# A change to a kernel

A Trainium2 kernel in raw Bass. Each change is traced through the code before it is run; then its result is given, and at the end why.

## The inputs

The reference program's inputs, by name, type and shape:

~~~text
x: float32 [3125, 256]
src: int32 [53125]
dst: int32 [53125]
edge_attr_10: float32 [53125, 10]
edge_attr_4: float32 [53125, 4]
edge_weight: float32 [53125]
L0_gnn_w_00_0: float32 [64, 64]
L0_gnn_w_11_0: float32 [64, 64]
L0_gnn_w_01_1: float32 [64, 64]
L0_gnn_w_10_1: float32 [64, 64]
L0_gnn_fc_w1: float32 [10, 64]
L0_gnn_fc_w2: float32 [64, 1]
L1_gnn_W1: float32 [512, 512]
L1_gnn_b1: float32 [512]
L1_gnn_W2: float32 [512, 256]
L1_gnn_b2: float32 [256]
L2_gnn_W: float32 [256, 256]
L2_gnn_att_src: float32 [8, 32]
L2_gnn_att_dst: float32 [8, 32]
L2_gnn_bias: float32 [256]
L2_gnn_ln_gamma: float32 [256]
L2_gnn_ln_beta: float32 [256]
L3_gnn_epsilon: float32 [1, 1]
L3_gnn_w1: float32 [512, 256]
L3_gnn_b1: float32 [512]
L3_gnn_g1: float32 [512]
L3_gnn_beta1: float32 [512]
L3_gnn_w2: float32 [256, 512]
L3_gnn_b2: float32 [256]
L3_gnn_g2: float32 [256]
L3_gnn_beta2: float32 [256]
~~~

## The kernel

This version passes the check below. Parts that the changes do not touch are left out, as marked.

~~~python
from contextlib import ExitStack
import numpy as np
import concourse.bass as bass
import concourse.mybir as mybir
F32 = mybir.dt.float32
I32 = mybir.dt.int32
ALU = mybir.AluOpType
ACT = mybir.ActivationFunctionType
AX = mybir.AxisListType
DVE_ONLY = (mybir.EngineType.DVE,)
PE_ONLY = (mybir.EngineType.PE,)
SP_ONLY = (mybir.EngineType.SP,)
P = 128
N, D = 3125, 256
E = 53125
NW = -(-N // P)
LAST = N - (NW - 1) * P
U = 8
NT = 440
assert NT % U == 0 and NT * P >= E + NW * (P - 1)
ER = 125
EC = E // ER
MUL = 64
HID = 512
HEADS, CH = 8, 32
# ... lines 26 to 29 left out
REC = 7
SRC, DST, EWT, COEF = 0, 1, 2, 3
# ... lines 32 to 38 left out
def wait_at_least(eng, sem, value):
    if not isinstance(value, int) or value > 0:
        eng.wait_ge(sem, value)
def wait_alone(eng, sem, value, waited):
    if not isinstance(value, int) or value > 0:
        eng.wait_ge(sem, value)
        eng.sem_inc(waited, 1)
# ... lines 46 to 62 left out
def lagged(n, lag):
    return not isinstance(n, int) or n >= lag
class Chain:
    def __init__(self, eng, sem, at=0):
        self.eng, self.sem, self.at = eng, sem, at
    def link(self, ins):
        ins.then_inc(self.sem, 1)
        self.at = self.at + 1
        self.eng.wait_ge(self.sem, self.at)
def one(ap):
    return ap.rearrange("p a f -> p (a f)")
def gnn_kernel(nc, x, src, dst, attr10, attr4, ew, w00, w11, w01, w10, fc1, fc2, W1, b1, W2, b2,
               gW, att_s, att_d, gbias, ggam, gbet, eps3, w1, b31, g1, be1, w2, b32, g2, be2, out):
    with ExitStack() as ctx:
        def sb(name, shape, dt=F32):
            return ctx.enter_context(nc.sbuf_tensor(name, shape, dt))
        def sem(name):
            return ctx.enter_context(nc.semaphore(name))
# ... lines 81 to 83 left out
        tab2 = nc.dram_tensor("tab2", (N, D + HEADS), F32, kind="Internal").ap()
# ... lines 85 to 87 left out
        accf = sb("acc", [P, NW * HID + 8 * HID])
        acc0 = accf[:, 0:NW * ACCW].rearrange("p (w f) -> p w f", f=ACCW)
        acc = accf[:, 0:NW * HID].rearrange("p (w f) -> p w f", f=HID)
        wbig = accf[:, NW * HID:]
        big = sb("big", [P, NW * HID])
        ring = sb("ring", [P, U, HID])
        rec = sb("rec", [P, NT, REC])
        wp = sb("wp", [P, NT + 1])
        w128 = wp[:, 1:]
        plan = sb("plan", [P, NT + 2 * U], I32)
        first = plan[0:1, 0:NT]
        win = plan[32:33, :]
# ... lines 100 to 103 left out
        oh = sb("oh", [P, U, P])
        ohk = sb("ohk", [P, 2, 4, P])
        stage = sb("stage", [P, 2, ACCW])
        turned = sb("turned", [P, 2, A0])
        ident = sb("ident", [P, P])
        iota_n = sb("iota_n", [P, P])
# ... lines 110 to 118 left out
        wts = sb("wts", [P, 5 * D + 16])
        rows = ring[:, 2:5, :].rearrange("p u f -> p (u f)")
        ps = ctx.enter_context(nc.psum_tensor("ps", [P, 8, 512], F32))
# ... lines 122 to 143 left out
        cnt = accf[0:ER, o:o + NW + 1]; o += NW + 1
# ... lines 145 to 162 left out
        waited = sem("waited")
        s_in = sem("a_inputs"); s_fc = sem("a_radial_weights"); s_set = sem("a_set"); s_w0 = sem("l0_weights")
        s_p = sem("a_pool"); s_blk = sem("b_block"); s_blkT = sem("b_turned"); s_cpT = sem("b_turned_kept")
# ... lines 166 to 394 left out
        s_g = [sem(f"gathered_{u}") for u in range(U)]
# ... lines 396 to 399 left out
        def gather_rows(pool, table, width, s_free, pas, g0, s_rec=None):
# ... lines 401 to 414 left out
        def window_values(eng_only, n, lag):
            _, v = nc.values_load_multi_w_load_instructions(
                win[0:1, bass.ds(n + (U - lag), U)], engines=eng_only, min_val=0, max_val=NW - 1,
                skip_runtime_bounds_check_because="the plan clamps the window")
# ... lines 419 to 425 left out
        s_rec, s_co, s_c0, s_oh, s_o0, s_ohk, s_mm, s_acc = sems(
            "e0", "records", "coef", "coef0", "onehot", "scaled0", "scaled", "products", "added")
        pas = 0
        g0 = 16 * (NT // U) * pas
        ohc = big[:, 0:4 * 4 * P].rearrange("p (b k n) -> p b k n", b=4, k=4)
        with nc.Block() as block:
            @block.sync
            def _(sp):
                with sp.Fori(0, NT // U) as it:
                    _, v = nc.values_load_multi_w_load_instructions(
                        first[0:1, bass.ds(it * U, U)], engines=SP_ONLY, min_val=0, max_val=E,
                        skip_runtime_bounds_check_because="the plan clamps the first edge")
# ... lines 438 to 459 left out
            def _(dve):
                state = {}
                def add(m, u):
                    dve.wait_ge(s_mm, m + 1)
                    wait_at_least(dve, s_acc, m)
                    a = one(acc0[:, bass.ds(state["w"][(u + 3) % U], 1), 0:A0 + 1])
                    p = ps[:, 2 * (u % 4):2 * (u % 4) + 2, :].rearrange("p b f -> p (b f)")[:, 0:A0 + 1]
                    dve.tensor_tensor(a, a, p, ALU.add).then_inc(s_acc, 1)
# ... lines 468 to 503 left out
        s_cp, s_tp, s_tk, s_mm, s_x, s_deg = sems("p0", "sums_kept", "turned", "turned_kept", "products", "added", "degree")
# ... lines 505 to 507 left out
                def step(w, u, i):
                    wait_at_least(act, s_tp, w - 1)
                    act.activation(stage[:, u, 0:A0], one(acc0[:, bass.ds(w, 1), 0:A0]), ACT.Copy).then_inc(s_cp, 1)
# ... lines 511 to 552 left out
        s_wd, s_h, s_t, s_tk, s_mm, s_uk, s_vk, s_st = sems(
# ... lines 554 to 562 left out
                def step(w, u, i):
                    sp.wait_ge(s_uk, w + 1)
                    store_rows(sp, tab1, w, ring[:, u, :], s_st[u])
# ... lines 566 to 577 left out
                def step(w, u, i):
                    dve.wait_ge(s_t, w + 1)
                    wait_at_least(dve, s_mm, w - 1)
                    dve.tensor_copy(turned[:, u, 0:D], ps[:, u, 0:D]).then_inc(s_tk, 1)
                    dve.wait_ge(s_mm, w + 1)
                    dve.tensor_tensor(one(V[:, bass.ds(w, 1), :]), ps[:, 4 + u, :], b1r, ALU.add).then_inc(s_vk, 1)
# ... lines 584 to 592 left out
                def step(w, u, i):
                    wait_at_least(act, s_t, w - 1)
                    act.activation(stage[:, u, 0:D], one(xs[:, bass.ds(w, 1), :]), ACT.Relu,
                                   bias=nbias[:, bass.ds(w, 1)], scale=rstd[:, bass.ds(w, 1)]).then_inc(s_h, 1)
                    if not isinstance(w, int) or w >= 1:
                        keep(w - 1, 1 - u, i - 1 + u)
# ... lines 599 to 621 left out
        s_oh, s_t, s_tk, s_x, s_za, s_z, s_q, s_acc = sems(
            "e1", "onehot", "turned", "turned_kept", "expanded", "hidden_sum", "hidden",
            "products", "added")
        pas = 1
        g0 = 16 * (NT // U) * pas
        with nc.Block() as block:
# ... lines 628 to 636 left out
                def step(n, u, it):
                    act.wait_ge(s_t, n + 1)
                    wait_at_least(act, s_x, n - 1)
                    act.activation(ohk[:, u % 2, 0, :], ps[:, u % 2, 0:P], ACT.Copy).then_inc(s_tk, 1)
                    if lagged(n, 1):
                        relu(n - 1, (u - 1) % U)
# ... lines 643 to 645 left out
            def _(dve):
                state = {}
# ... lines 648 to 652 left out
                def add(m, u):
                    dve.wait_ge(s_q, m + 1)
                    wait_at_least(dve, s_acc, m)
                    a = one(acc[:, bass.ds(state["w"][(u + 3) % U], 1), 0:HID])
                    dve.tensor_tensor(a, a, ps[:, 4 + u % 2, :], ALU.add).then_inc(s_acc, 1)
# ... lines 658 to 673 left out
            def _(pe):
                state = {}
# ... lines 676 to 695 left out
        s_cp, s_tp, s_tk, s_mm, s_t1, s_x = sems("p1", "sums_kept", "turned", "turned_kept", "products", "biased", "added")
        with nc.Block() as block:
# ... lines 698 to 703 left out
                def step(w, u, i):
                    wait_at_least(act, s_tp, w - 1)
                    act.activation(stage[:, u, 0:HID], one(acc[:, bass.ds(w, 1), 0:HID]), ACT.Copy).then_inc(s_cp, 1)
                over_windows(act, step)
            @block.tensor
            def _(pe):
                def step(w, u, i):
# ... lines 711 to 716 left out
                    wait_at_least(pe, s_t1, w - 1)
# ... lines 718 to 720 left out
                    last.then_inc(s_mm, 1)
                over_windows(pe, step)
            @block.vector
            def _(dve):
                dve.wait_ge(s_w, 64)
                def step(w, u, i):
                    dve.wait_ge(s_tp, w + 1)
                    wait_at_least(dve, s_mm, w - 1)
                    dve.tensor_copy(turned[:, u, 0:HID], ps[:, u, :]).then_inc(s_tk, 1)
                    dve.wait_ge(s_mm, w + 1)
                    dve.scalar_tensor_tensor(ring[:, 0, 0:D], b2r, deg[:, bass.ds(w, 1)], ps[:, 4 + u, 0:D],
                                             ALU.mult, ALU.add).then_inc(s_t1, 1)
                    dve.wait_ge(s_t1, w + 1)
                    xw = one(xs[:, bass.ds(w, 1), :])
                    dve.scalar_tensor_tensor(xw, ring[:, 0, 0:D], rdeg[:, bass.ds(w, 1)], xw,
                                             ALU.mult, ALU.add).then_inc(s_x, 1)
                over_windows(dve, step)
                dve.wait_ge(s_x, NW)
        GA = D + 2 * HEADS
        gWa = wts[:, 0:2 * GA].rearrange("p (k f) -> p k f", k=2)
        attr_ = rows[:, 0:2 * D].rearrange("p (s f) -> p s f", s=2)
        h2 = big[:, 0:NW * GA].rearrange("p (w f) -> p w f", f=GA)
        fin = sb("fin", [P, NW, HEADS])
        sm = sb("sm", [P, NW, HEADS])
        nm = 2
        s_wa, s_ch, s_h, s_t, s_tk, s_mm, s_vk, s_st = sems(
            "n2", "scores_weights", "chain", "rows", "turned", "turned_kept", "products",
            "rows_kept", "stored")
        with nc.Block() as block:
# ... lines 750 to 754 left out
                def step(w, u, i):
                    sp.wait_ge(s_vk, w + 1)
                    store_rows(sp, tab2, w, one(h2[:, bass.ds(w, 1), 0:D + HEADS]), s_st)
                    store_rows(sp, tab2a, w, one(h2[:, bass.ds(w, 1), D:D + HEADS]), s_st)
# ... lines 759 to 761 left out
            def _(dve):
# ... lines 763 to 771 left out
                def step(w, u, i):
                    dve.wait_ge(s_t, w + 1)
                    wait_at_least(dve, s_mm, w - 1)
                    dve.tensor_copy(turned[:, u, 0:D], ps[:, u, 0:D]).then_inc(s_tk, 1)
                    dve.wait_ge(s_mm, w + 1)
                    dve.tensor_copy(one(h2[:, bass.ds(w, 1), :]), ps[:, 2 + u, 0:GA]).then_inc(s_vk, 1)
# ... lines 778 to 780 left out
            def _(act):
                norm_root(act, nm)
                def step(w, u, i):
                    wait_at_least(act, s_t, w - 1)
                    act.activation(stage[:, u, 0:D], one(xs[:, bass.ds(w, 1), :]), ACT.Relu,
                                   bias=nbias[:, bass.ds(w, 1)], scale=rstd[:, bass.ds(w, 1)]).then_inc(s_h, 1)
                over_windows(act, step)
            @block.gpsimd
            def _(pool):
                accumulate_clear(pool, s_clr, D + HEADS, 2)
            @block.tensor
            def _(pe):
                pe.wait_ge(s_wa, 1)
                def step(w, u, i):
                    pe.wait_ge(s_h, w + 1)
                    wait_at_least(pe, s_tk, w - 1)
                    for k in range(2):
                        last = nc.tensor.transpose(ps[:, u, P * k:P * (k + 1)], stage[:, u, P * k:P * (k + 1)], ident[:, :])
                    last.then_inc(s_t, 1)
                    pe.wait_ge(s_tk, w + 1)
                    wait_at_least(pe, s_vk, w - 1)
                    for k in range(2):
                        last = nc.tensor.matmul(ps[:, 2 + u, 0:GA], turned[:, u, P * k:P * (k + 1)], gWa[:, k, :],
                                                start=(k == 0), stop=(k == 1))
                    last.then_inc(s_mm, 1)
                over_windows(pe, step)
# ... lines 807 to 820 stand in the diff
        lst = small[0:TH, o + 3 * P:o + 4 * P]
# ... lines 822 to 953 stand in the diff
                    ch.link(dve.tensor_tensor(lst[:, 0:P - 1], dT[:, 1:P], dT[:, 0:P - 1], ALU.not_equal))
# ... lines 955 to 1070 stand in the diff
        def heads(ap):
            return ap.rearrange("p w (h c) -> p w h c", c=CH)
        def per_head(ap):
            return ap.rearrange("p w (h o) -> p w h o", o=1).to_broadcast([P, NW, HEADS, CH])
        o2 = acc[:, :, 0:D]
        s_ch, s_s, s_p, s_n = sems("p2", "chain", "self_exponent", "self_weight", "normed")
        with nc.Block() as block:
            @block.sync
            def _(sp):
                for row, src_ in ((gb, gbias), (gg, ggam), (gB, gbet)):
                    sp.dma_start(row, bcast_row(src_, D)).then_inc(s_w, 16)
                sp.wait_ge(s_w, 160)
            @block.scalar
            def _(act):
                act.wait_ge(s_s, 1)
                act.activation(sm[:, :, :], sm[:, :, :], ACT.Exp).then_inc(s_p, 1)
                norm_root(act, 3)
                with act.Fori(0, NW) as w:
                    ow = one(o2[:, bass.ds(w, 1), :])
                    act.activation(ow, ow, ACT.Identity, bias=nbias[:, bass.ds(w, 1)],
                                   scale=rstd[:, bass.ds(w, 1)]).then_inc(s_n, 1)
            @block.vector
            def _(dve):
                ch = Chain(dve, s_ch)
                ch.link(dve.tensor_tensor(sm[:, :, :], h2[:, :, D:D + HEADS], h2[:, :, D + HEADS:GA], ALU.add))
                ch.link(dve.scalar_tensor_tensor(sm[:, :, :], sm[:, :, :], SLOPE, sm[:, :, :], ALU.mult, ALU.max))
                dve.tensor_tensor(sm[:, :, :], sm[:, :, :], fin[:, :, :], ALU.subtract).then_inc(s_s, 1)
                dve.wait_ge(s_p, 1)
                den = acc[:, :, GQ:GQ + HEADS]
                ch.link(dve.tensor_tensor(den, acc[:, :, D:GQ], sm[:, :, :], ALU.add))
# ... lines 1101 to 1119 left out
        with nc.Block() as block:
            @block.sync
            def _(sp):
                sp.dma_start(w1n, w1.rearrange("(r p) f -> p r f", p=P)).then_inc(s_w, 16)
                sp.dma_start(w2n, w2.rearrange("(r p) f -> p r f", p=P)).then_inc(s_w, 16)
                sp.dma_start(epsn[:, :], eps3.to_broadcast([P, 1])).then_inc(s_w, 16)
# ... lines 1126 to 1135 left out
                    dve.wait_ge(s_t, 2 * g + 2)
                    dve.tensor_copy(w2T[:, 2 * g:2 * g + 2, :].rearrange("p k f -> p (k f)"), ps[:, 2 * g + 1, :]).then_inc(s_tk, 1)
                dve.wait_ge(s_tk, 4)
            @block.tensor
            def _(pe):
                pe.wait_ge(s_w, 208)
                for g in range(2):
                    for r in range(4):
                        last = nc.tensor.transpose(ps[:, 2 * g, P * r:P * (r + 1)], w1n[:, r, P * g:P * (g + 1)], ident[:, :])
                    last.then_inc(s_t, 1)
                    for k in range(2):
                        for r in range(2):
                            c = P * (2 * g + k)
                            last = nc.tensor.transpose(ps[:, 2 * g + 1, D * k + P * r:D * k + P * (r + 1)],
                                                       w2n[:, r, c:c + P], ident[:, :])
                    last.then_inc(s_t, 1)
            @block.scalar
            def _(act):
                norm_root(act, nm)
                with act.Fori(0, NW) as w:
                    act.activation(one(hn[:, bass.ds(w, 1), :]), one(xs[:, bass.ds(w, 1), :]), ACT.Relu,
                                   bias=nbias[:, bass.ds(w, 1)], scale=rstd[:, bass.ds(w, 1)]).then_inc(s_h, 1)
            @block.gpsimd
            def _(pool):
                accumulate_clear(pool, s_clr, D, 3)
# ... lines 1161 to 1167 stand in the diff
                gather_rows(pool, tab3, D, s_acc, pas, g0)
            @block.vector
            def _(dve):
                state = {}
                def add(m, u):
                    dve.wait_ge(s_q, m + 1)
                    wait_at_least(dve, s_acc, m)
                    a = one(acc[:, bass.ds(state["w"][(u + 2) % U], 1), 0:D])
                    dve.tensor_tensor(a, a, ps[:, u % 2, 0:D], ALU.add).then_inc(s_acc, 1)
                def step(n, u, it):
                    if u == 0:
                        wait_at_least(dve, s_oh, n)
                        dve.tensor_copy(co[:, :, 0], rec[:, bass.ds(n, U), EWT])
                        local_dst(dve, n, it, pas, s_oh, n)
                        state["w"] = window_values(DVE_ONLY, n, 2)
                    wait_at_least(dve, s_q, n + 1 - U)
                    dve.tensor_scalar(oh[:, u, :], iota_n[:, :], dl[:, u:u + 1], co[:, u, 0:1],
                                      ALU.is_equal, ALU.mult).then_inc(s_oh, 1)
                    if lagged(n, 2):
                        add(n - 2, (u - 2) % U)
                over_tiles(dve, step)
                state["w"] = window_values(DVE_ONLY, NT, 2)
                for k in (2, 1):
                    add(NT - k, U - k)
            @block.tensor
            def _(pe):
                def step(n, u, it):
                    pe.wait_ge(s_oh, n + 1)
                    pe.wait_ge(s_g[u], g0 + 16 + it * 16)
                    wait_at_least(pe, s_acc, n - 1)
                    nc.tensor.matmul(ps[:, u % 2, 0:D], oh[:, u, :], ring[:, u, 0:D], start=True, stop=True).then_inc(s_q, 1)
# ... lines 1199 to 1201 left out
        s_g0, s_t, s_tk, s_mm, s_y = sems("p3", "combined", "turned", "turned_kept", "products", "biased")
        with nc.Block() as block:
            @block.sync
            def _(sp):
                for row, src_ in ((r0, b31), (r1, g1), (r2, be1)):
                    sp.dma_start(row, bcast_row(src_, HID)).then_inc(s_w, 16)
                sp.wait_ge(s_w, 256)
            @block.vector
            def _(dve):
                def biased(w, u):
                    dve.wait_ge(s_mm, w + 1)
# ... lines 1213 to 1216 left out
                def step(w, u, i):
                    wait_at_least(dve, s_t, w - 1)
                    dve.scalar_tensor_tensor(stage[:, u, 0:D], one(hn[:, bass.ds(w, 1), :]), epsn[:, 0:1],
                                             one(acc[:, bass.ds(w, 1), 0:D]), ALU.mult, ALU.add).then_inc(s_g0, 1)
                    if lagged(w, 1):
                        biased(w - 1, 1 - u)
# ... lines 1223 to 1227 left out
            def _(act):
                def step(w, u, i):
                    act.wait_ge(s_t, w + 1)
                    wait_at_least(act, s_mm, w - 1)
                    act.activation(turned[:, u, 0:D], ps[:, u, 0:D], ACT.Copy).then_inc(s_tk, 1)
# ... lines 1233 to 1235 left out
            def _(pe):
                def step(w, u, i):
# ... lines 1238 to 1247 left out
                    last.then_inc(s_mm, 1)
# ... lines 1249 to 1251 left out
        s_n, s_ga, s_be, s_r, s_t, s_tk, s_mm, s_y = sems(
            "q3", "normed", "scaled", "shifted", "relu", "turned", "turned_kept", "products", "biased")
        with nc.Block() as block:
            @block.sync
            def _(sp):
                for row, src_ in ((c0, b32), (c1, g2), (c2, be2)):
                    sp.dma_start(row, bcast_row(src_, D)).then_inc(s_w, 16)
                sp.wait_ge(s_w, 304)
            @block.scalar
            def _(act):
                def norm(w, u):
                    wait_at_least(act, s_t, w - 1)
                    act.activation(stage[:, u, 0:HID], one(y1[:, bass.ds(w, 1), :]), ACT.Identity,
                                   bias=nbias[:, bass.ds(w, 1)], scale=rstd[:, bass.ds(w, 1)]).then_inc(s_n, 1)
# ... lines 1266 to 1268 left out
                def step(w, u, i):
                    norm(w, u)
                    if lagged(w, 1):
                        relu(w - 1, 1 - u)
# ... lines 1273 to 1276 left out
            def _(dve):
                def turn(w, u):
                    dve.wait_ge(s_t, w + 1)
                    wait_at_least(dve, s_mm, w - 1)
                    dve.tensor_copy(turned[:, u, 0:HID], ps[:, u, :]).then_inc(s_tk, 1)
# ... lines 1282 to 1304 left out
            def _(pe):
                def turn(w, u):
                    pe.wait_ge(s_r, w + 1)
                    wait_at_least(pe, s_tk, w - 1)
                    for k in range(4):
                        last = nc.tensor.transpose(ps[:, u, P * k:P * (k + 1)], stage[:, u, P * k:P * (k + 1)], ident[:, :])
                    last.then_inc(s_t, 1)
# ... lines 1312 to 1318 left out
                def step(w, u, i):
                    turn(w, u)
                    if lagged(w, 1):
                        products(w - 1, 1 - u)
# ... lines 1323 to 1325 left out
        with nc.Block() as block:
            @block.scalar
            def _(act):
                with act.Fori(0, NW) as w:
                    yw = one(y2[:, bass.ds(w, 1), :])
                    act.activation(yw, yw, ACT.Identity, bias=nbias[:, bass.ds(w, 1)],
                                   scale=rstd[:, bass.ds(w, 1)]).then_inc(s_n, 1)
# ... lines 1333 to 1346 left out
                def step(w, u, i):
                    sp.wait_ge(s_o, w + 1)
                    store_rows(sp, out, w, one(xs[:, bass.ds(w, 1), :]), s_out)
# ... lines 1350 to 1357 left out
def kernel(**inputs):
# ... lines 1359 to 1362 left out
    for name in _INS:
        a = np.ascontiguousarray(inputs[name])
        arrays[f"in_{name}"] = a
        args.append(nc.dram_tensor(f"in_{name}", a.shape, mybir.dt.from_np(a.dtype), kind="ExternalInput").ap())
# ... lines 1367 to 1370 left out
~~~

## The check

Each version is built for the chip and then run in the instruction-level simulator with its race detector on. The run must end, and the outputs must be finite and agree with the reference within bounds. A version can fail by a data race, a semaphore race, a deadlock, NaN or inf, wrong values, a read of memory that it has not written, or a refusal by the build. The simulator fills memory that was never written with NaN and refuses most reads of bytes that still belong to an earlier tile.

## Change 1, to the kernel above

~~~diff
--- before.py
+++ after.py
@@ -807,14 +807,18 @@
         GQ = D + HEADS
         TH = U * HEADS
         NG = NT // U
-        assert NG % 2 == 1
-        ring2 = (ring[:, :, :], wbig.rearrange("p (u f) -> p u f", u=U))
-        oh2 = (oh[:, :, :], turned[:, :, :].rearrange("p a f -> p (a f)")[:, 0:U * P].rearrange("p (u n) -> p u n", u=U))
+        B3 = 3
+        assert NG % B3 == 1
+        spare = big[:, NW * GA:]
+        ring2, oh2 = [], []
+        for k, home in enumerate((ring.rearrange("p u f -> p (u f)"), wbig, spare)):
+            ring2.append(home[:, 0:U * GQ].rearrange("p (u f) -> p u f", u=U))
+            oh2.append(spare[:, U * GQ + k * U * P:U * GQ + (k + 1) * U * P].rearrange("p (u n) -> p u n", u=U))
+        as2 = [wts[:, k * TH:(k + 1) * TH] for k in range(B3)]
         oht = ohk[:, :, :, :].rearrange("p a b n -> p (a b) n")
         small = stage[:, :, :].rearrange("p a f -> p (a f)")
-        as2 = (small[:, 0:TH], small[:, TH:2 * TH])
-        dlx = small[:, 2 * TH:3 * TH]
-        o = 3 * TH
+        dlx = small[:, 0:TH]
+        o = TH
         tT = small[0:TH, o:o + 2 * P]
         aT, dT = tT[:, 0:P], tT[:, P:2 * P]
         rst = small[0:TH, o + 2 * P:o + 3 * P]
@@ -822,132 +826,135 @@
         run = small[0:TH, o + 4 * P:o + 5 * P]
         fl = small[:, o + 5 * P:o + 5 * P + 2 * TH]
         assert o + 5 * P + 2 * TH <= 2 * ACCW
-        idx2 = sb("idx2", [P, 2, U], I32)
-        dl2 = sb("dl2", [P, 2, U])
+        idx2 = sb("idx2", [P, B3, U], I32)
+        dl2 = sb("dl2", [P, B3, U])
         mt = sb("mt", [P, HEADS, U])
         run0 = sb("run0", [P, HEADS, U + 1])
-        m9 = sb("m9", [P, 2, HEADS, U + 1])
+        m9 = sb("m9", [P, B3, HEADS, U + 1])
         kb = sb("kb", [P, U])
-        sa = sb("sa", [P, 2, U + 1, 2 * HEADS])
+        sa = sb("sa", [P, B3, U + 1, 2 * HEADS])
         sself = sb("sself", [P, U, HEADS])
         ex = sb("ex", [P, TH])
-        rr = sb("rr", [P, 2, TH])
+        rr = sb("rr", [P, B3, TH])
         tmp = sb("tmp", [P, GQ])
-        (s_idx2, s_dl2, s_dx, s_oh, s_as, s_t1, s_t1k, s_ch, s_fl, s_t2, s_t2k, s_mm, s_ch2, s_self, s_adk, s_sh, s_r,
+        (s_idx2, s_dl2, s_dx, s_oh, s_as, s_t1, s_t1k, s_ch, s_fl, s_t2, s_t2k, s_mm, s_ch2, s_self, s_sh, s_r,
          s_t4, s_t4k, s_x, s_ex, s_p, s_msg, s_sc, s_q, s_acc, s_set, s_kb, s_fin) = sems(
             "e2", "sources", "local", "dst_by_head", "onehots", "scores", "turned", "turned_kept", "chain", "last",
-            "turned_back", "back_kept", "maxima", "chain2", "self", "dst_scores", "shift", "scale", "onehots_turned",
+            "turned_back", "back_kept", "maxima", "chain2", "self", "shift", "scale", "onehots_turned",
             "onehots_turned_kept", "expanded", "exponent", "weights", "message", "scaled", "products", "added", "set",
-            "restart", "last_shift")
-        s_g2 = [s_g, [sem(f"e2_gathered_{u}") for u in range(U)]]
-        base2 = (16 * (NT // U) * 2, 0)
+            "exponent_chain", "last_shift")
+        s_g2 = [sem(f"e2_gathered_{k}") for k in range(B3)]
         C2 = 13
         def over_groups(eng, step):
-            step(0, 0, 1)
-            step(1, 1, 1)
-            step(2, 0, 2)
-            with eng.Fori(2, NG // 2 + 1) as i:
-                step(i * 2 - 1, 1, i)
-                step(i * 2, 0, i + 1)
+            for g in range(B3):
+                step(g, g, 1)
+            with eng.Fori(1, NG // B3) as i:
+                for b in range(B3):
+                    step(i * B3 + b, b, i + 1)
+            for g in range(NG - 1, NG + 2):
+                step(g, g % B3, g // B3 + 1)
+        def has_a(g):
+            return not isinstance(g, int) or g < NG
+        def has_b(g):
+            return not isinstance(g, int) or 1 <= g <= NG
+        def windows_of(eng_type, n):
+            return nc.values_load_multi_w_load_instructions(
+                win[0:1, bass.ds(n + U, U)], engines=(eng_type,), min_val=0, max_val=NW - 1,
+                skip_runtime_bounds_check_because="the plan clamps the window")[1]
         with nc.Block() as block:
             @block.gpsimd
             def _(pool):
-                def step(g, par, cnt):
-                    if lagged(g, 2):
-                        wait_alone(pool, s_as, g - 1, waited)
-                    pool.tensor_copy(idx2[:, par, :], rec[:, bass.ds(g * U, U), SRC]).then_inc(s_idx2, 1)
+                def step(g, b, cnt):
+                    if not has_a(g):
+                        return
+                    if lagged(g, B3):
+                        wait_alone(pool, s_as, g - 2, waited)
+                    pool.tensor_copy(idx2[:, b, :], rec[:, bass.ds(g * U, U), SRC]).then_inc(s_idx2, 1)
                     wait_alone(pool, s_idx2, g + 1, waited)
                     for u in range(U):
-                        if lagged(g, 2):
-                            wait_alone(pool, s_q, (g - 2) * U + u + 1, waited)
-                        pool.indirect_dma_start(ring2[par][:, u, 0:GQ], None, tab2,
-                                                bass.IndirectOffsetOnAxis(idx2[:, par, u:u + 1], 0)).then_inc(s_g2[par][u], 16)
+                        if lagged(g, B3):
+                            wait_alone(pool, s_q, (g - B3) * U + u + 1, waited)
+                        pool.indirect_dma_start(ring2[b][:, u, :], None, tab2,
+                                                bass.IndirectOffsetOnAxis(idx2[:, b, u:u + 1], 0)).then_inc(s_g2[b], 16)
                 over_groups(pool, step)
             @block.scalar
             def _(act):
                 act.wait_ge(s_set, 2)
-                def step(g, par, cnt):
-                    v = nc.values_load_multi_w_load_instructions(
-                        win[0:1, bass.ds(g * U + U, U)], engines=(mybir.EngineType.Activation,), min_val=0, max_val=NW - 1,
-                        skip_runtime_bounds_check_because="the plan clamps the window")[1]
-                    wait_at_least(act, s_sh, g)
-                    wait_at_least(act, s_x, g - 1)
-                    for u in range(U):
-                        act.activation(sself[:, u, :], one(h2[:, bass.ds(v[u], 1), D:D + HEADS]), ACT.Copy)
-                        last = act.activation(sa[:, par, u + 1, HEADS:], one(h2[:, bass.ds(v[u], 1), D + HEADS:GA]), ACT.Copy)
-                    last.then_inc(s_self, 1)
-                    for u in range(U):
-                        act.wait_ge(s_g2[par][u], cnt * 16 + base2[par])
-                    wait_at_least(act, s_ex, g - 1)
-                    act.activation(as2[par].rearrange("p (u h) -> p u h", u=U), ring2[par][:, :, D:GQ], ACT.Copy).then_inc(s_as, 1)
-                    act.wait_ge(s_t1, g + 1)
-                    wait_at_least(act, s_fl, g)
-                    act.activation(tT, ps[0:TH, 0, 0:2 * P], ACT.Copy).then_inc(s_t1k, 1)
-                    for h in range(2):
-                        act.wait_ge(s_t4, 2 * g + h + 1)
-                        if not h:
-                            wait_at_least(act, s_x, g)
-                        act.activation(oht[:, 4 * h:4 * h + 4, :].rearrange("p b n -> p (b n)"), ps[:, 2 + h, :],
-                                       ACT.Copy).then_inc(s_t4k, 1)
-                    act.wait_ge(s_t2, g + 1)
-                    wait_at_least(act, s_mm, g)
-                    act.activation(fl.rearrange("p (u s h) -> p s u h", s=2, h=HEADS),
-                                   ps[:, 1, 0:2 * TH].rearrange("p (s u h) -> p s u h", s=2, h=HEADS),
-                                   ACT.Copy).then_inc(s_t2k, 1)
-                    act.wait_ge(s_sh, g + 1)
-                    for u in range(U):
-                        wait_at_least(act, s_fin, g * U + u)
-                        act.activation(one(fin[:, bass.ds(v[u], 1), :]), sa[:, par, u + 1, 0:HEADS], ACT.Copy).then_inc(s_fin, 1)
-                    act.activation(rr[:, par, :], rr[:, par, :], ACT.Exp).then_inc(s_r, 1)
-                    act.wait_ge(s_ex, g + 1)
-                    act.activation(ring2[par][:, :, D:GQ], ex[:, :].rearrange("p (u h) -> p u h", u=U), ACT.Exp).then_inc(s_p, 1)
+                def step(g, b, cnt):
+                    k, bk = g - 1, (b - 1) % B3
+                    if has_b(g):
+                        act.wait_ge(s_sh, k + 1)
+                        act.activation(rr[:, bk, :], rr[:, bk, :], ACT.Exp).then_inc(s_r, 1)
+                    if has_a(g):
+                        act.wait_ge(s_g2[b], cnt * (16 * U))
+                        wait_at_least(act, s_ex, g - 2)
+                        act.activation(as2[b].rearrange("p (u h) -> p u h", u=U), ring2[b][:, :, D:GQ], ACT.Copy).then_inc(s_as, 1)
+                    if has_b(g):
+                        act.wait_ge(s_ex, k + 1)
+                        act.activation(ring2[bk][:, :, D:GQ], ex[:, :].rearrange("p (u h) -> p u h", u=U), ACT.Exp).then_inc(s_p, 1)
+                    if has_a(g):
+                        act.wait_ge(s_t1, g + 1)
+                        wait_at_least(act, s_fl, g)
+                        act.activation(tT, ps[0:TH, 0, 0:2 * P], ACT.Copy).then_inc(s_t1k, 1)
+                        for h in range(2):
+                            act.wait_ge(s_t4, 2 * g + h + 1)
+                            if not h:
+                                wait_at_least(act, s_x, g)
+                            act.activation(oht[:, 4 * h:4 * h + 4, :].rearrange("p b n -> p (b n)"), ps[:, 2 + h, :],
+                                           ACT.Copy).then_inc(s_t4k, 1)
+                        act.wait_ge(s_t2, g + 1)
+                        wait_at_least(act, s_mm, g)
+                        act.activation(fl.rearrange("p (u s h) -> p s u h", s=2, h=HEADS),
+                                       ps[:, 1, 0:2 * TH].rearrange("p (s u h) -> p s u h", s=2, h=HEADS),
+                                       ACT.Copy).then_inc(s_t2k, 1)
+                        v = windows_of(mybir.EngineType.Activation, g * U)
+                        wait_at_least(act, s_x, g - 2)
+                        for u in range(U):
+                            act.activation(sself[:, u, :], one(h2[:, bass.ds(v[u], 1), D:D + HEADS]), ACT.Copy)
+                            last = act.activation(sa[:, b, u + 1, HEADS:], one(h2[:, bass.ds(v[u], 1), D + HEADS:GA]), ACT.Copy)
+                        last.then_inc(s_self, 1)
+                    if has_b(g):
+                        v = windows_of(mybir.EngineType.Activation, k * U)
+                        for u in range(U):
+                            wait_at_least(act, s_fin, k * U + u)
+                            act.activation(one(fin[:, bass.ds(v[u], 1), :]), sa[:, bk, u + 1, 0:HEADS], ACT.Copy).then_inc(s_fin, 1)
                 over_groups(act, step)
             @block.vector
             def _(dve):
                 state = {}
-                def scaled(m, par, u):
+                def scaled(m, b, u):
                     wait_at_least(dve, s_acc, m)
-                    r8 = rr[:, par, HEADS * u:HEADS * (u + 1)].rearrange("p (h o) -> p h o", o=1)
+                    r = rr[:, b, HEADS * u:HEADS * (u + 1)]
+                    r8 = r.rearrange("p (h o) -> p h o", o=1)
                     a = one(acc[:, bass.ds(state["w"][u], 1), 0:GQ])
                     dve.tensor_tensor(tmp[:, 0:D].rearrange("p (h c) -> p h c", c=CH), a[:, 0:D].rearrange("p (h c) -> p h c", c=CH),
                                       r8.to_broadcast([P, HEADS, CH]), ALU.mult)
-                    dve.tensor_tensor(tmp[:, D:GQ], a[:, D:GQ], rr[:, par, HEADS * u:HEADS * (u + 1)], ALU.mult).then_inc(s_sc, 1)
-                def message(m, par, u):
-                    row = ring2[par][:, u, 0:D].rearrange("p (h c) -> p h c", c=CH)
-                    p = ring2[par][:, u, D:GQ].rearrange("p (h o) -> p h o", o=1).to_broadcast([P, HEADS, CH])
+                    dve.tensor_tensor(tmp[:, D:GQ], a[:, D:GQ], r, ALU.mult).then_inc(s_sc, 1)
+                def message(b, u):
+                    row = ring2[b][:, u, 0:D].rearrange("p (h c) -> p h c", c=CH)
+                    p = ring2[b][:, u, D:GQ].rearrange("p (h o) -> p h o", o=1).to_broadcast([P, HEADS, CH])
                     dve.tensor_tensor(row, row, p, ALU.mult).then_inc(s_msg, 1)
                 def add(m, u):
                     dve.wait_ge(s_q, m + 1)
                     dve.wait_ge(s_sc, m + 1)
-                    a = one(acc[:, bass.ds(state["w"][u + 1], 1), 0:GQ])
+                    a = one(acc[:, bass.ds(state["w"][u], 1), 0:GQ])
                     dve.tensor_tensor(a, tmp[:, :], ps[:, 6 + u % 2, 0:GQ], ALU.add).then_inc(s_acc, 1)
-                def sum_two(g, par, us):
-                    n = g * U
-                    if us[0] == 0:
-                        dve.wait_ge(s_p, g + 1)
-                        dve.wait_ge(s_r, g + 1)
-                        state["w"] = nc.values_load_multi_w_load_instructions(
-                            win[0:1, bass.ds(n + (U - 1), U + 1)], engines=DVE_ONLY, min_val=0, max_val=NW - 1,
-                            skip_runtime_bounds_check_because="the plan clamps the window")[1]
-                        message(n, par, 0)
-                    for u in us:
-                        scaled(n + u, par, u)
-                        if u + 1 < U:
-                            message(n + u + 1, par, u + 1)
-                        add(n + u, u)
-                def prepare(g, par):
-                    wait_at_least(dve, s_oh, g)
-                    dve.tensor_tensor(dl2[:, par, :], rec[:, bass.ds(g * U, U), DST], w128[:, bass.ds(g * U, U)],
+                def destinations(g, b):
+                    wait_at_least(dve, s_oh, g - 2)
+                    dve.tensor_tensor(dl2[:, b, :], rec[:, bass.ds(g * U, U), DST], w128[:, bass.ds(g * U, U)],
                                       ALU.subtract).then_inc(s_dl2, 1)
                     dve.wait_ge(s_dl2, g + 1)
                     wait_at_least(dve, s_t1, g)
                     dve.tensor_copy(dlx.rearrange("p (u h) -> p u h", u=U),
-                                    dl2[:, par, :].rearrange("p (u o) -> p u o", o=1).to_broadcast([P, U, HEADS])).then_inc(s_dx, 1)
-                    wait_at_least(dve, s_q, (g - 1) * U)
-                    for u in range(U):
-                        last = dve.tensor_scalar(oh2[par][:, u, :], iota_n[:, :], dl2[:, par, u:u + 1], None, ALU.is_equal)
-                    last.then_inc(s_oh, 1)
-                def running(g, par):
+                                    dl2[:, b, :].rearrange("p (u o) -> p u o", o=1).to_broadcast([P, U, HEADS])).then_inc(s_dx, 1)
+                def onehots(g, b, us):
+                    if us[0] == 0 and lagged(g, B3):
+                        dve.wait_ge(s_q, (g - 2) * U)
+                    for u in us:
+                        last = dve.tensor_scalar(oh2[b][:, u, :], iota_n[:, :], dl2[:, b, u:u + 1], None, ALU.is_equal)
+                    if us[-1] == U - 1:
+                        last.then_inc(s_oh, 1)
+                def running(g):
                     dve.wait_ge(s_t1k, g + 1)
                     wait_at_least(dve, s_t2, g)
                     ch = Chain(dve, s_ch, at=g * 3)
@@ -955,116 +962,149 @@
                     ch.link(dve.tensor_scalar(rst[:, 1:P], lst[:, 0:P - 1], -BIG, None, ALU.mult))
                     ch.link(dve.tensor_tensor_scan(run, rst, aT, -BIG, ALU.add, ALU.max))
                     dve.tensor_tensor(run, run, lst, ALU.mult).then_inc(s_fl, 1)
-                def shifts(g, par):
-                    ch = Chain(dve, s_ch2, at=g * C2)
-                    n = g * U
+                def beginnings(k):
+                    n = k * U
+                    wait_at_least(dve, s_sh, k)
+                    ch = state["ch"] = Chain(dve, s_ch2, at=k * C2)
                     ch.link(dve.tensor_tensor(kb[:, :], wp[:, bass.ds(n + 1, U)], wp[:, bass.ds(n, U)], ALU.is_equal))
                     ch.link(dve.tensor_scalar(kb[:, :], kb[:, :], BIG, -BIG, ALU.mult, ALU.add))
                     ch.link(dve.tensor_copy(run0[:, :, 1:], kb[:, :].rearrange("p (o u) -> p o u", o=1).to_broadcast([P, HEADS, U])))
-                    dve.wait_ge(s_mm, g + 1)
+                def shifts(k, b):
+                    ch = state["ch"]
+                    before = (b - 1) % B3
+                    dve.wait_ge(s_mm, k + 1)
                     p4 = ps[:, 4, 0:2 * TH].rearrange("p (u s h) -> p h u s", s=2, h=HEADS)
                     ch.link(dve.tensor_scalar(mt[:, :, :], p4[:, :, :, 1], BIG, -BIG, ALU.mult, ALU.add))
                     ch.link(dve.tensor_tensor(mt[:, :, :], mt[:, :, :], p4[:, :, :, 0], ALU.add))
-                    dve.wait_ge(s_self, g + 1)
-                    m = m9[:, par, :, :]
+                    dve.wait_ge(s_self, k + 1)
+                    m = m9[:, b, :, :]
                     ch.link(dve.tensor_tensor(m[:, :, 1:], mt[:, :, :], sself[:, :, :].rearrange("p u h -> p h u"), ALU.max))
-                    ch.link(dve.tensor_copy(m[:, :, 0:1], m9[:, 1 - par, :, U:U + 1]))
+                    ch.link(dve.tensor_copy(m[:, :, 0:1], m9[:, before, :, U:U + 1]))
                     ch.link(dve.tensor_tensor_scan(m.rearrange("p h u -> p (h u)"), run0[:, :, :].rearrange("p h u -> p (h u)"),
                                                    m.rearrange("p h u -> p (h u)"), -BIG, ALU.add, ALU.max))
-                    s9 = sa[:, par, :, :]
+                    s9 = sa[:, b, :, :]
                     ch.link(dve.tensor_tensor(mt[:, :, :], m[:, :, 1:], s9[:, 1:, HEADS:].rearrange("p u h -> p h u"), ALU.add))
+                    wait_at_least(dve, s_fin, (k - 2) * U)
                     ch.link(dve.scalar_tensor_tensor(s9[:, 1:, 0:HEADS].rearrange("p u h -> p h u"), mt[:, :, :], SLOPE, mt[:, :, :],
                                                      ALU.mult, ALU.max))
-                    ch.link(dve.tensor_copy(s9[:, 0, 0:HEADS], sa[:, 1 - par, U, 0:HEADS]))
-                    r = rr[:, par, :].rearrange("p (u h) -> p u h", u=U)
+                    ch.link(dve.tensor_copy(s9[:, 0, 0:HEADS], sa[:, before, U, 0:HEADS]))
+                    r = rr[:, b, :].rearrange("p (u h) -> p u h", u=U)
                     ch.link(dve.tensor_tensor(r, s9[:, 0:U, 0:HEADS], s9[:, 1:, 0:HEADS], ALU.subtract))
                     ch.link(dve.tensor_scalar(r, r, 0.0, None, ALU.min))
                     dve.tensor_tensor(r, r, kb[:, :].rearrange("p (u o) -> p u o", o=1).to_broadcast([P, U, HEADS]),
                                       ALU.add).then_inc(s_sh, 1)
-                def exponents(g, par):
-                    dve.wait_ge(s_x, g + 1)
+                def exponents(k, b):
+                    dve.wait_ge(s_x, k + 1)
                     x4 = ps[:, 5, 0:2 * TH].rearrange("p (u s h) -> p u s h", s=2, h=HEADS)
                     e = ex[:, :].rearrange("p (u h) -> p u h", u=U)
-                    wait_at_least(dve, s_p, g)
-                    ch = Chain(dve, s_kb, at=g * 3)
-                    ch.link(dve.tensor_tensor(e, x4[:, :, 1, :], as2[par].rearrange("p (u h) -> p u h", u=U), ALU.add))
+                    wait_at_least(dve, s_p, k)
+                    ch = Chain(dve, s_kb, at=k * 3)
+                    ch.link(dve.tensor_tensor(e, x4[:, :, 1, :], as2[b].rearrange("p (u h) -> p u h", u=U), ALU.add))
                     ch.link(dve.scalar_tensor_tensor(e, e, SLOPE, e, ALU.mult, ALU.max))
                     ch.link(dve.tensor_tensor(e, e, x4[:, :, 0, :], ALU.subtract))
                     dve.tensor_scalar(e, e, 0.0, None, ALU.min).then_inc(s_ex, 1)
                 dve.memset(rst[:, 0:1], -BIG)
                 dve.memset(run0[:, :, 0:1], -BIG)
-                dve.memset(m9[:, 1, :, :], 0.0)
-                dve.memset(sa[:, 1, U, 0:HEADS], 0.0)
+                dve.memset(m9[:, B3 - 1, :, :], 0.0)
+                dve.memset(sa[:, B3 - 1, U, 0:HEADS], 0.0)
                 dve.memset(lst[:, P - 1:P], 1.0)
                 dve.tensor_tensor(fin[:, :, :], h2[:, :, D:D + HEADS], h2[:, :, D + HEADS:GA], ALU.add).then_inc(s_set, 1)
                 dve.wait_ge(s_set, 1)
                 dve.scalar_tensor_tensor(fin[:, :, :], fin[:, :, :], SLOPE, fin[:, :, :], ALU.mult, ALU.max).then_inc(s_set, 1)
                 dve.wait_ge(s_set, 2)
-                def step(g, par, cnt):
-                    before = lagged(g, 1)
-                    if before:
-                        sum_two(g - 1, 1 - par, (0, 1))
-                    prepare(g, par)
-                    if before:
-                        sum_two(g - 1, 1 - par, (2, 3))
-                    running(g, par)
-                    if before:
-                        sum_two(g - 1, 1 - par, (4, 5))
-                    shifts(g, par)
-                    if before:
-                        sum_two(g - 1, 1 - par, (6, 7))
-                    exponents(g, par)
+                def chunk(g, b, u):
+                    k, bk = g - 1, (b - 1) % B3
+                    if u == 0:
+                        if has_a(g):
+                            destinations(g, b)
+                        if has_b(g):
+                            beginnings(k)
+                    elif u == 1 and has_b(g):
+                        shifts(k, bk)
+                    elif u == 2 and has_a(g):
+                        onehots(g, b, range(0, 4))
+                    elif u == 3 and has_a(g):
+                        onehots(g, b, range(4, U))
+                    elif u == 4 and has_b(g):
+                        exponents(k, bk)
+                    elif u == 5 and has_a(g):
+                        running(g)
+                def step(g, b, cnt):
+                    summed = lagged(g, 2)
+                    n, bn = (g - 2) * U, (b - 2) % B3
+                    if summed:
+                        dve.wait_ge(s_p, g - 1)
+                        dve.wait_ge(s_r, g - 1)
+                        state["w"] = windows_of(mybir.EngineType.DVE, n)
+                        message(bn, 0)
+                        message(bn, 1)
+                    for u in range(U):
+                        if summed:
+                            scaled(n + u, bn, u)
+                            if u + 2 < U:
+                                message(bn, u + 2)
+                        chunk(g, b, u)
+                        if summed:
+                            add(n + u, u)
                 over_groups(dve, step)
-                sum_two(NG - 1, 0, tuple(range(U)))
             @block.tensor
             def _(pe):
-                def sums(g, par, us):
+                def product(n, b, u):
+                    pe.wait_ge(s_msg, n + u + 1)
+                    wait_at_least(pe, s_acc, n + u - 1)
+                    nc.tensor.matmul(ps[:, 6 + u % 2, 0:GQ], oh2[b][:, u, :], ring2[b][:, u, :],
+                                     start=True, stop=True).then_inc(s_q, 1)
+                def maxima(b, us):
                     for u in us:
-                        n = g * U + u
-                        pe.wait_ge(s_msg, n + 1)
-                        wait_at_least(pe, s_acc, n - 1)
-                        nc.tensor.matmul(ps[:, 6 + u % 2, 0:GQ], oh2[par][:, u, :], ring2[par][:, u, 0:GQ],
-                                         start=True, stop=True).then_inc(s_q, 1)
-                def step(g, par, cnt):
-                    before = lagged(g, 1)
-                    if before:
-                        sums(g - 1, 1 - par, (0, 1))
-                    pe.wait_ge(s_as, g + 1)
-                    wait_alone(pe, s_dx, g + 1, waited)
-                    wait_alone(pe, s_t1k, g, waited)
-                    nc.tensor.transpose(ps[0:TH, 0, 0:P], as2[par], ident[:, :])
-                    nc.tensor.transpose(ps[0:TH, 0, P:2 * P], dlx, ident[:, :]).then_inc(s_t1, 1)
-                    pe.wait_ge(s_oh, g + 1)
-                    wait_at_least(pe, s_t4k, g * 2)
-                    for h in range(2):
-                        for u in range(4 * h, 4 * h + 4):
-                            last = nc.tensor.transpose(ps[:, 2 + h, P * (u % 4):P * (u % 4 + 1)], oh2[par][:, u, :], ident[:, :])
-                        last.then_inc(s_t4, 1)
-                    if before:
-                        sums(g - 1, 1 - par, (2, 3))
-                    pe.wait_ge(s_fl, g + 1)
-                    wait_alone(pe, s_t2k, g, waited)
-                    nc.tensor.transpose(ps[:, 1, 0:TH], run, ident[0:TH, 0:TH])
-                    nc.tensor.transpose(ps[:, 1, TH:2 * TH], lst, ident[0:TH, 0:TH]).then_inc(s_t2, 1)
-                    pe.wait_ge(s_t2k, g + 1)
-                    wait_at_least(pe, s_sh, g)
+                        last = nc.tensor.matmul(ps[:, 4, 16 * u:16 * u + 16], oh2[b][:, u, :], fl[:, 16 * u:16 * u + 16],
+                                                start=True, stop=True)
+                    return last
+                def expand(b, us):
+                    for u in us:
+                        last = nc.tensor.matmul(ps[:, 5, 16 * u:16 * u + 16], oht[:, u, :], sa[:, b, u + 1, :],
+                                                start=True, stop=True)
+                    return last
+                def turn(b, h):
+                    for u in range(4 * h, 4 * h + 4):
+                        last = nc.tensor.transpose(ps[:, 2 + h, P * (u % 4):P * (u % 4 + 1)], oh2[b][:, u, :], ident[:, :])
+                    last.then_inc(s_t4, 1)
+                def chunk(g, b, u):
+                    k, bk = g - 1, (b - 1) % B3
+                    if u == 0 and has_b(g):
+                        maxima(bk, range(4, U)).then_inc(s_mm, 1)
+                    elif u == 2 and has_b(g):
+                        pe.wait_ge(s_sh, k + 1)
+                        pe.wait_ge(s_t4k, 2 * k + 2)
+                        wait_at_least(pe, s_ex, k)
+                        expand(bk, range(0, 4))
+                    elif u == 3 and has_b(g):
+                        expand(bk, range(4, U)).then_inc(s_x, 1)
+                    elif u == 4 and has_a(g):
+                        pe.wait_ge(s_as, g + 1)
+                        wait_alone(pe, s_dx, g + 1, waited)
+                        wait_alone(pe, s_t1k, g, waited)
+                        nc.tensor.transpose(ps[0:TH, 0, 0:P], as2[b], ident[:, :])
+                        nc.tensor.transpose(ps[0:TH, 0, P:2 * P], dlx, ident[:, :]).then_inc(s_t1, 1)
+                        pe.wait_ge(s_oh, g + 1)
+                        wait_at_least(pe, s_t4k, g * 2)
+                        turn(b, 0)
+                    elif u == 5 and has_a(g):
+                        turn(b, 1)
+                    elif u == 6 and has_a(g):
+                        pe.wait_ge(s_fl, g + 1)
+                        wait_alone(pe, s_t2k, g, waited)
+                        nc.tensor.transpose(ps[:, 1, 0:TH], run, ident[0:TH, 0:TH])
+                        nc.tensor.transpose(ps[:, 1, TH:2 * TH], lst, ident[0:TH, 0:TH]).then_inc(s_t2, 1)
+                    elif u == 7 and has_a(g):
+                        pe.wait_ge(s_t2k, g + 1)
+                        wait_at_least(pe, s_sh, g)
+                        maxima(b, range(0, 4))
+                def step(g, b, cnt):
                     for u in range(U):
-                        last = nc.tensor.matmul(ps[:, 4, 16 * u:16 * u + 16], oh2[par][:, u, :], fl[:, 16 * u:16 * u + 16],
-                                                start=True, stop=True)
-                    last.then_inc(s_mm, 1)
-                    if before:
-                        sums(g - 1, 1 - par, (4, 5))
-                    pe.wait_ge(s_sh, g + 1)
-                    pe.wait_ge(s_t4k, 2 * g + 2)
-                    wait_at_least(pe, s_ex, g)
-                    for u in range(U):
-                        last = nc.tensor.matmul(ps[:, 5, 16 * u:16 * u + 16], oht[:, u, :], sa[:, par, u + 1, :],
-                                                start=True, stop=True)
-                    last.then_inc(s_x, 1)
-                    if before:
-                        sums(g - 1, 1 - par, (6, 7))
+                        if lagged(g, 2):
+                            product((g - 2) * U, (b - 2) % B3, u)
+                        chunk(g, b, u)
                 over_groups(pe, step)
-                sums(NG - 1, 0, range(U))
         gb, gg, gB = (rows[:, D * k:D * (k + 1)] for k in range(3))
         def over_w(row, n=D):
             return row.rearrange("p (o f) -> p o f", o=1).to_broadcast([P, NW, n])
@@ -1161,7 +1201,7 @@
         ew8 = dl
         s_oh, s_q, s_acc, s_ew = sems("e3", "onehot", "products", "added", "weights")
         pas = 2
-        g0 = 16 * (NT // U * 2 + NG // 2 + 1)
+        g0 = 16 * (NT // U) * pas
         with nc.Block() as block:
             @block.gpsimd
             def _(pool):
~~~

### Trace

1. Hunks, in order.
- Setup: `B3 = 3`; `ring2` becomes three flat homes (`ring`, `wbig`, `spare = big[:, NW * GA:]`); `oh2` moves from `oh`/`turned` into `spare`; `as2` moves from `small` to `wts`; `dlx` and the following `small` offsets shift.
- `idx2`, `dl2`, `m9`, `sa`, `rr` grow from 2 to 3 slots; `s_adk` goes; `s_g2` is three new semaphores; `over_groups` runs NG + 2 steps.
- Pool, ACT: three-deep gathers, with stage A (group g) and stage B (group k = g-1) split.
- DVE, PE: work is cut into eight chunks between the sums of group g-2; `add` and `scaled` both use `state["w"][u]`.
- e3: `g0 = 16 * (NT // U) * pas`.

2. Shapes. NW = 25, GA = 272, GQ = 264, NG = 55, and 55 % 3 = 1, so the assert holds. `spare` has 12800 - 6800 = 6000 columns; its last use ends at 2112 + 3·1024 = 5184. `ring` and `wbig` have 4096 columns against 2112. `as2` ends at column 192 of 1296. `small` needs 64 + 640 + 128 = 832, less than before. SBUF grows by 32+32+288+576+256 = 1184 bytes per partition. The total cannot be formed because declarations are left out. The semaphore tuple and the name list both have 28 entries, and fewer semaphores exist than before.

3. Does anything live in the new homes? `wts` columns 0 to 543 held `gWa`, read only in block n2; e2 loads nothing into `wts`. `rows` lies in `ring`; `attr_` belongs to n2 and `gb`, `gg`, `gB` are loaded in p2, after e2. `spare` is beyond `h2`. Its earlier use is partly in left-out lines, but no printed later block reads a value from it. `ring.rearrange(...)` is called on the tensor itself, where the other printed code slices first; the builder's handling is not printed, and a plain `tensor.rearrange` is a form the language gives. That is a small residual risk.

4. Trip counts. `over_groups` does g = 0,1,2 with count 1; the loop i = 1..17 covers 3..53 with count i+1; the tail is 54, 55, 56 with slots 0,1,2 and counts 19. For g = 54, A and B run; for 55, B and the sums of 53; for 56, only the sums of 54. All 55 groups go through A, B and sums once. `win` is read up to column 432+8+8 = 448 of 456.

5. Gathers. Eight DMAs add 128 to `s_g2[b]`; ACT waits `cnt * (16 * U)`, which is 128 for g = 0 and 256 for g = 3. Can a later round fill the count early? Group g's DMAs issue only after `wait_alone(pool, s_as, g - 2, waited)`, so group g-3 was fully received. The Trainium skill's DMA page warns of shared counts for DMAs in flight; here only the full total of the round is awaited. The same wait frees `idx2[b]`, and `s_q, (g - B3) * U + u + 1` frees ring row u.

6. Can a middle step g block? DVE enters on `s_p`, `s_r` >= g-1, both from ACT step g-1, and sends messages 0 and 1. PE does product 0, then finishes maxima of k, giving `s_mm` = g. DVE chunk 1 then runs `shifts`, with `s_self` = g from ACT step g-1, giving `s_sh` = g. PE chunks 2 and 3 expand, giving `s_x` = g; DVE chunk 3 gives `s_oh` = g+1; DVE chunk 4 gives `s_ex` = g. ACT has by then passed `s_sh`, emitted `s_as` = g+1 and now emits `s_p`. PE chunk 4 transposes, giving `s_t1`; ACT gives `s_t1k`; DVE chunk 5 gives `s_fl`; PE chunk 6 gives `s_t2`; ACT, after both turns, gives `s_t2k`; PE chunk 7 runs. Product u needs the add of u-2, and add u needs product u, which PE issues before its own chunk u. No cycle appears.

7. The ends. At g = 0 `has_b` is false and every lagged wait is zero or skipped. At g = 55 DVE runs `beginnings`, `shifts`, `exponents` for 54, and ACT gives `s_p` = `s_r` = 55, which DVE awaits at 56 as g-1 = 55. The Chain count is 3 links in `beginnings` and 10 in `shifts`, equal to C2 = 13; `exponents` has 3 links against `at=k * 3`.

8. Single buffers. `sself` is written by ACT in step g while `shifts(g-1)` reads it in the same step: ACT has passed `act.wait_ge(s_sh, k + 1)` first. `fl` waits `s_mm, g`; `tT` waits `s_fl, g`; `dlx` waits `s_t1, g`; `oht` waits `s_x, g`; `ex` waits `s_p, k`; `kb` and `run0` wait `s_sh, k`; `tmp` waits `s_acc, m`. Each is the increment of the last reader or of a later instruction on that reader's engine.

9. Triple buffers. `oh2[b]` is overwritten after `s_q, (g - 2) * U`, so all products of g-3 are complete, and PE's earlier reads complete in order by the tensor page of the Trainium skill. `as2[b]` waits `s_ex, g - 2`. `sa[b]` score columns wait `s_x, g - 2`; its shift columns wait `s_fin, (k - 2) * U`, and DVE has already passed `s_x` for k-3 in `exponents`. `dl2[b]` waits `s_oh, g - 2`. `rr[b]` was last read by `scaled` of k-3, finished before `add` by `s_sc`. The carry slot for group 0 is (0-1) % 3 = 2, matching the memsets of `m9[:, B3 - 1]` and `sa[:, B3 - 1]`.

10. PSUM. Bank 4 is written in chunk 7 after `s_sh, g`, then in chunk 0, and DVE reads after `s_mm`. Bank 5 waits `s_ex, k`; banks 2 and 3 wait `s_t4k, g * 2`; bank 0 waits `s_t1k`; bank 1 waits `s_t2k`; banks 6 and 7 wait `s_acc, n + u - 1`. No two engines meet in a bank. Each matmul has `start=True` and none accumulates, so clearing the bank's bits between the halves loses no data.

11. Values. Formerly `scaled` read the previous tile's window (`win` from n + U - 1, index u) and `add` wrote the current one. Now both use the current window. Where the window is the same, nothing differs. Where it changes, `kb` is -BIG and `r` becomes exp of about -BIG, that is 0, so the term is 0 times the new window's contents. Can those be NaN? p1 read `acc[..., 0:HID]` for every window into results, so these bytes were written and finite. The body of `accumulate_clear` is left out, but finite contents suffice. The product is zero and the first `add` stores the new sum.

12. e3. `s_g` is no longer used in e2, so its value is that of two passes, 16·55·2 = 1760; `g0` is now that. The old value included 28 extra rounds from e2, removed with them.

13. Added ACT register loads (two `windows_of` per step) raise register use; the builder's register policy is not printed, and only eight values are needed at a time.

14. Forecast: no fault was found in ordering, counts, space of the views or values. The riskiest access is `scaled` reading a fresh window, closed by the zero `r` over finite `acc`; next is `sself`, closed by `act.wait_ge(s_sh, k + 1)`. The remaining doubt is the build: `ring.rearrange`, registers and the unseen space total. A pass is expected.

Verdict before the run: it passes the check (chance of passing: 82 in 100).

### Result

The version passed the check.

## Why change 1 passed

A near version deadlocked:

~~~text
DeadlockException: Deadlock detected!
simulate(): machine quiescent with 9 timeline(s) still parked — deadlock:
  Core 0: PL waits for an instruction of its own.
  The program has branches, so an instruction said to be still to come may never run.
  Core 0: PL is stuck at I-8578 (EventSemaphore, just before kernel.py:407): gathered_0 (Sem127) is 1760 and must be >= 2208. PL I-8585 (DMACopy, kernel.py:410) would add 16, but comes 5 instructions after this wait, on the same engine; 1 more instruction would add to it.
[cut]
~~~

From that version to this one:

~~~diff
--- before.py
+++ after.py
@@ -1202,5 +1202,5 @@
         s_oh, s_q, s_acc, s_ew = sems("e3", "onehot", "products", "added", "weights")
         pas = 2
-        g0 = 16 * (NT // U * 2 + NG // 2 + 1)
+        g0 = 16 * (NT // U) * pas
         with nc.Block() as block:
             @block.gpsimd
~~~

The easiest place to break lies outside the rewritten e2 block, in e3's `g0`. Before the change, e2 gathered its even groups on `s_g` through `s_g2 = [s_g, ...]`. With NG = 55 that is 28 groups, so each `gathered_u` gained 28 · 16 = 448 on top of the two earlier passes' 16 · 55 · 2 = 1760. The old `g0 = 16 * (NT // U * 2 + NG // 2 + 1)` is 16 · 138 = 2208, which matched.

The change gives e2 its own `e2_gathered_{k}` semaphores, so `gathered_0` enters e3 at 1760. `g0 = 16 * (NT // U) * pas` with `pas = 2` is 1760 too.

The near version differs only in keeping the old formula. Its message shows PL at I-8578 with `gathered_0` at 1760 and a required 2208, while I-8585, which would add 16, comes later on the same engine. The missing 448 can therefore never arrive. The body of `gather_rows` is left out, but the message prints both numbers. PE's printed `pe.wait_ge(s_g[u], g0 + 16 + it * 16)` uses the same base.

The rule comes from the code and the message: a wait's base must equal the increments made on that semaphore before it. A simulator pass settles nothing about the chip (not run).

The trace in hindsight. The forecast was right. Step 12 decided it: it recounted 16·55·2 = 1760 and the 28 removed rounds, which is the 448 separating 1760 from 2208. It did not follow a stale base to the hang that the near run shows. Step 6 traced the new e2 block to no cycle, and the pass agrees. Some points rested on left-out lines: the count entering e3 (`gather_rows`), the value of `BIG` behind the zero `r` in step 11, and earlier uses of `spare` in step 3. The pass settles the doubts about the build: `ring.rearrange`, the registers and the space total, in the checker.

To carry over. When a change moves one phase's DMA increments to new semaphores, recount the base constant of every later phase that still waits on the old ones. Here e3's `g0` had to lose exactly e2's 28 rounds of 16.
